# A change to a kernel

A Trainium2 kernel in Tile for eight cores. Each change is traced through the code before it is run; then its result is given, and at the end why.

## The inputs

From the reference program:

~~~python
kernel_name = 'mk_seq_postln_d1_jaxref_r8_f10af3'
~~~

The reference program's inputs, by name, type and shape, before any split over the cores:

~~~text
L0_attn_x: bfloat16 [4, 512, 128]
L0_attn_W_qkv: bfloat16 [384, 128]
L0_attn_W_out: bfloat16 [128, 128]
L0_ffn_gate_w: bfloat16 [64, 128]
L0_ffn_gate_bias: bfloat16 [64]
L0_ffn_Wg: bfloat16 [64, 88, 128]
L0_ffn_Wu: bfloat16 [64, 88, 128]
L0_ffn_Wd: bfloat16 [64, 128, 88]
L0_ffn_Sg: bfloat16 [176, 128]
L0_ffn_Su: bfloat16 [176, 128]
L0_ffn_Sd: bfloat16 [128, 176]
~~~

## The kernel

This version passes the check below.

~~~python
import numpy as np
import ml_dtypes
import concourse.bass as bass
from concourse import mybir
F32 = mybir.dt.float32
BF = mybir.dt.bfloat16
F16 = mybir.dt.float16
ACT = mybir.ActivationFunctionType
ALU = mybir.AluOpType
CORES = ("core_a", "core_b", "hbm")
SC = 0.0625
DEN_MIN = 1e-6 * (8.0 ** 0.5) * SC
def input_shard_spec():
    return {
        "L0_attn_x": (("core_a", "core_b"), None, None),
        "L0_ffn_Wg": (CORES, None, None),
        "L0_ffn_Wu": (CORES, None, None),
        "L0_ffn_Wd": (CORES, None, None),
        "L0_ffn_Sg": (CORES, None),
        "L0_ffn_Su": (CORES, None),
        "L0_ffn_Sd": (None, CORES),
    }
def _tables():
    p = np.arange(128)
    causal = (p[:, None] <= p[None, :]) * SC
    head = (p[:, None] // 8 == np.arange(16)[None, :]) * SC
    blk = np.repeat(head[:, :, None], 9, axis=2).reshape(128, 144)
    jm = (p[:, None] // 8 % 4 == np.arange(4)[None, :]).astype(np.float32)
    fl = np.tile(np.array([[0.0, 1.0]], np.float32), (128, 1))
    c32 = np.concatenate([jm, fl], axis=1).astype(np.float32)
    tab = np.concatenate([causal.astype(np.float16), blk.astype(np.float16),
                          np.ascontiguousarray(c32).view(np.float16)], axis=1)
    e2 = np.zeros((4, 32, 2, 128))
    for k in range(2):
        for r in range(120):
            e2[:, 8 * k + r % 8, k, r] = 1.0
        e2[:, 16, k, 120:] = 1.0
    return np.ascontiguousarray(tab), e2.reshape(128, 256).astype(ml_dtypes.bfloat16)
def kernel(tc, ins, outs):
    nc = tc.nc
    PE, DVE, ACTE, POOL, SP = nc.tensor, nc.vector, nc.scalar, nc.gpsimd, nc.sync
    ins = {k: v[tuple(slice(None) for _ in v.shape)] for k, v in ins.items()}
    out = outs[0][:, :, :]
    tab_np, e2_np = _tables()
    tab_d = nc.inline_tensor(tab_np, "ctab")
    e2_d = nc.inline_tensor(e2_np, "e2tab")
    x_d = ins["L0_attn_x"]
    from contextlib import ExitStack
    with ExitStack() as es:
        cst = es.enter_context(tc.sbuf_pool(name="cst", bufs=1))
        wk = es.enter_context(tc.sbuf_pool(name="wk", bufs=1))
        rot = es.enter_context(tc.sbuf_pool(name="rot", bufs=6))
        ps = es.enter_context(tc.psum_pool(name="ps", bufs=8))
        def bank(dt=F32):
            return ps.tile([128, 512 if dt == F32 else 1024], dt, name="bank", tag="bank")
        wA = wk.tile([128, 8, 768], BF, name="wA")
        wB = wk.tile([128, 8, 768], BF, name="wB")
        wD = wk.tile([128, 8, 768], BF, name="wD")
        every = [wk.tile([32, 8, 256], BF, name=f"every{h}") for h in range(4)]
        cc = es.enter_context(tc.collective(replica_groups=[list(range(8))],
                                            shared_outs=[wA[:], wD[:], wB[:], *(e[:] for e in every)], sems=7))
        es.enter_context(tc.manual_schedule())
        def send(k, dst, src):
            n = cc.remote_dma_broadcast_einops(dst[:], src, remote_sem=cc.sems[k], repeat="R p f -> S p R f")
            cc.wait_inc(cc.sems[k], n, acquire=[dst[:]])
        xs = wk.tile([128, 4, 128], BF, name="xs")
        wq = wk.tile([128, 3, 128], BF, name="wq")
        natG = wk.tile([128, 768], BF, name="natG")
        natU = wk.tile([128, 768], BF, name="natU")
        natD = wk.tile([128, 768], BF, name="natD")
        tab = cst.tile([128, 284], F16, name="tab")
        wo = wk.tile([128, 128], BF, name="wo")
        gw = wk.tile([64, 128], BF, name="gw")
        gbias = cst.tile([128, 64], BF, name="gbias")
        e2 = cst.tile([128, 2, 128], BF, name="e2")
        SP.dma_start(out=xs[:], in_=x_d[0].rearrange("(p c) e -> p c e", p=128))
        ACTE.dma_start(out=wq[:], in_=ins["L0_attn_W_qkv"].rearrange("(o s) e -> o s e", o=128))
        warm = cst.tile([128, 256], BF, name="warm")
        inv = cst.tile([128, 128], BF, name="inv")
        DVE.memset(inv[:], 1.0 / 128.0)
        DVE.memset(warm[:], 1.0)
        DVE.memset(natG[96:128, :], 0.0)
        DVE.memset(natU[96:128, :], 0.0)
        DVE.memset(natD[:], 0.0)
        gu = []
        for nat, w, s in ((natG, "L0_ffn_Wg", "L0_ffn_Sg"), (natU, "L0_ffn_Wu", "L0_ffn_Su")):
            W = ins[w].rearrange("e i h -> e (i h)")
            S = ins[s].rearrange("i h -> (i h)")
            gu.append([(nat[0:112, :], W[:, 0:14 * 768].rearrange("e (i f) -> i e f", i=14)),
                       (nat[112:120, 0:512], W[:, 14 * 768:88 * 128]),
                       (nat[120:123, :], S[0:3 * 768].rearrange("(r f) -> r f", r=3)),
                       (nat[123:124, 0:512], S[3 * 768:22 * 128].rearrange("(r f) -> r f", r=1))])
        def ld(eng, w, k):
            eng.dma_start(out=gu[w][k][0], in_=gu[w][k][1])
        ACTE.dma_start(out=tab[:], in_=tab_d[:, :])
        ACTE.preload_act_table(ACT.Exp)
        ld(SP, 0, 0)
        ld(SP, 1, 0)
        for k in (1, 2, 3):
            ld(SP, 0, k)
            ld(SP, 1, k)
        nD = natD[:].rearrange("h (e i) -> h e i", e=8)
        SP.dma_start(out=nD[:, :, 0:88], in_=ins["L0_ffn_Wd"].rearrange("e h i -> h e i"))
        SP.dma_start(out=nD[:, 0:3, 90:96], in_=ins["L0_ffn_Sd"][:, 0:18].rearrange("h (r t) -> h r t", t=6))
        SP.dma_start(out=nD[:, 3, 90:94], in_=ins["L0_ffn_Sd"][:, 18:22])
        SP.dma_start(out=wo[:], in_=ins["L0_attn_W_out"])
        SP.dma_start(out=gw[:], in_=ins["L0_ffn_gate_w"])
        SP.dma_start(out=gbias[:], in_=ins["L0_ffn_gate_bias"].partition_broadcast(128))
        SP.dma_start(out=e2[:], in_=e2_d[:, :].rearrange("p (k r) -> p k r", k=2))
        idb = cst.tile([128, 128], BF, name="idb")
        idh = cst.tile([128, 128], F16, name="idh")
        idf = cst.tile([128, 128], F32, name="idf")
        neg = cst.tile([128, 128], BF, name="neg")
        def ident(t):
            POOL.memset(t[:], 0.0)
            POOL.affine_select(out=t[:], in_=t[:], compare_op=ALU.not_equal, fill=1.0,
                               base=0, pattern=[[-1, 128]], channel_multiplier=1)
        ident(idb)
        POOL.memset(neg[:], 0.0)
        POOL.affine_select(out=neg[:], in_=neg[:], compare_op=ALU.is_ge, fill=-1.0e30,
                           base=0, pattern=[[1, 128]], channel_multiplier=-1)
        POOL.tensor_copy(idh[:], idb[:])
        ident(idf)
        mone = cst.tile([128, 1], F32, name="mone")
        V = wk.tile([128, 4, 16, 9], F16, name="V")
        DVE.memset(mone[:], -1.0)
        eps = cst.tile([128, 1], F32, name="eps")
        DVE.memset(eps[:], 1e-5)
        DVE.memset(V[:, :, :, 8:9], 1.0)
        half_dv = DVE.partition_id() % 2
        pF = bank()
        def fill(k, w=128):
            for _ in range(k):
                PE.matmul(pF[:, 0:w], lhsT=warm[:, 0:128], rhs=warm[:, 0:w], start=True, stop=True)
        fill(1, 256)
        pq = bank()
        pk = bank()
        for t in (pq, pk):
            PE.matmul(t[:, 0:256], lhsT=inv[:], rhs=warm[:, 0:256], start=True, stop=False)
        pkvs = {}
        for g in (1, 0):
            pkvs[g] = bank()
            PE.matmul(pkvs[g][:].rearrange("p (c s d) -> p c s d", c=2, s=2)[:, :, 0, :], lhsT=inv[:],
                      rhs=warm[:, 0:256].rearrange("p (c d) -> p c d", c=2), start=True, stop=False,
                      skip_group_check=True)
        fill(4)
        wqT = wk.tile([128, 384], BF, name="wqT")
        xo = wk.tile([128, 256], BF, name="xo")
        xp = wk.tile([128, 256], BF, name="xp")
        pb = bank(BF)
        for c in range(4):
            PE.transpose(pb[:, c * 128:(c + 1) * 128], xs[:, c, :], idb[:])
        pbt = pb[:, 0:512].rearrange("p (c t) -> p t c", c=4)
        DVE.tensor_copy(xo[:].rearrange("p (t c) -> p t c", c=4), pbt[:, bass.ds(half_dv * 64, 64), :])
        DVE.tensor_copy(xp[:].rearrange("p (t c) -> p t c", c=4), pbt[:, 0:64, :])
        pb = bank(BF)
        for c in range(3):
            PE.transpose(pb[:, c * 128:(c + 1) * 128], wq[:, c, :], idb[:])
        ACTE.copy(wqT[:].rearrange("p (o s) -> p o s", s=3), pb[:, 0:384].rearrange("p (s o) -> p o s", s=3))
        fill(5)
        PE.matmul(pq[:, 0:256], lhsT=wqT[:, 0:128], rhs=xo[:], start=False, stop=True)
        PE.matmul(pk[:, 0:256], lhsT=wqT[:, 128:256], rhs=xo[:], start=False, stop=True)
        for g in (1, 0):
            for c in range(2):
                lt = (xp, xo)[g][:, c * 128:(c + 1) * 128]
                PE.matmul(pkvs[g][:, c * 256:(c + 1) * 256], lhsT=lt, rhs=wqT[:, 128:384], start=False,
                          stop=(c == 1), skip_group_check=True)
        mines = [wk.tile([128, 768], BF, name=f"mine{k}") for k in range(3)]
        natP = wk.tile([128, 6, 128], BF, name="natP")
        def wtrans(h, ks=range(6), pb=None):
            pb = pb or bank(BF)
            for k in ks:
                if h == 1:
                    src = natP[:, k, :]
                else:
                    t = k % 3 + 3 * (h // 2)
                    src = (natG, natU)[k // 3][:, t * 128:(t + 1) * 128]
                PE.transpose(pb[:, k * 128:(k + 1) * 128], src, idb[:])
            return pb
        neg4 = neg[:].unsqueeze(1).to_broadcast([128, 4, 128])
        sbanks = {}
        def premask(c, r):
            pa = bank()
            PE.matmul(pa[:].rearrange("p (j l) -> p j l", j=4), lhsT=idb[:], rhs=neg4, start=True, stop=False)
            sbanks[c, r] = pa
        premask(0, 1)
        premask(0, 3)
        premask(0, 0)
        pA = wtrans(0)
        flag = cst.tile([128, 1], F32, name="flag")
        smask = cst.tile([128, 288], F16, name="smask")
        jm = tab[:, 272:280].bitcast(F32)
        fl = tab[:, 280:284].bitcast(F32)
        DVE.tensor_copy(flag[:], fl[:, bass.ds(half_dv, 1)])
        DVE.tensor_scalar(smask[:, 0:144], tab[:, 128:272], flag[:], None, op0=ALU.mult)
        DVE.tensor_copy(smask[:, 144:288], tab[:, 128:272])
        qT = wk.tile([128, 256], F16, name="qT")
        kT = wk.tile([128, 256], F16, name="kT")
        eq = wk.tile([128, 256], F32, name="eq")
        ek = wk.tile([128, 256], F32, name="ek")
        qx = wk.tile([128, 4, 256], F16, name="qx")
        Ks = {g: wk.tile([128, 2, 128], F16, name=f"K{g}") for g in range(2)}
        eks = {g: wk.tile([128, 2, 128], F32, name=f"ek{g}") for g in range(2)}
        pvs = {g: pkvs[g][:].rearrange("p (c s d) -> p c s d", c=2, s=2) for g in range(2)}
        ACTE.activation(eq[:], pq[:, 0:256], ACT.Exp, bias=mone[:])
        ACTE.activation(ek[:], pk[:, 0:256], ACT.Exp, bias=mone[:])
        for g in (1, 0):
            ACTE.activation(eks[g][:], pvs[g][:, :, 0, :], ACT.Exp, bias=mone[:])
            ACTE.copy(V[:, 2 * g:2 * g + 2, :, 0:8], pvs[g][:, :, 1, :].rearrange("p c (h d) -> p c h d", h=16))
        DVE.scalar_tensor_tensor(qT[:], eq[:], 1.0, pq[:, 0:256], op0=ALU.min, op1=ALU.max)
        for j in range(4):
            DVE.tensor_scalar(qx[:, j, :], qT[:], jm[:, j:j + 1], None, op0=ALU.mult)
        DVE.scalar_tensor_tensor(kT[:], ek[:], 1.0, pk[:, 0:256], op0=ALU.min, op1=ALU.max)
        for g in (1, 0):
            DVE.scalar_tensor_tensor(Ks[g][:], eks[g][:], 1.0, pvs[g][:, :, 0, :], op0=ALU.min, op1=ALU.max)
        ACTE.copy(mines[0][:], pA[:, 0:768])
        att = [wk.tile([128, 4, 4, 128], F16, name=f"att{c}") for c in range(2)]
        causal4 = tab[:, 0:128].unsqueeze(1).to_broadcast([128, 4, 128])
        def scores(c):
            pas = {}
            for r in range(4):
                on_act = (c, r) in sbanks
                pas[r] = sbanks[c, r] if on_act else bank()
                PE.matmul(pas[r][:].rearrange("p (j l) -> p j l", j=4),
                          lhsT=kT[32 * r:32 * r + 32, c * 128:(c + 1) * 128],
                          rhs=qx[32 * r:32 * r + 32, :, c * 128:(c + 1) * 128], start=not on_act, stop=True)
            return pas
        def mask(c, r, pas):
            pa3 = pas[r][:].rearrange("p (j l) -> p j l", j=4)
            if (c, r) in sbanks:
                ACTE.activation(att[c][:, r], pa3, ACT.Relu, scale=SC)
            else:
                DVE.tensor_tensor(att[c][:, r], pa3, causal4, op=ALU.mult)
        for a in (0, 3):
            POOL.tensor_copy(natP[:, a:a + 3, :].rearrange("h t (i e) -> h t i e", e=8),
                             natD[:].rearrange("h (e i t) -> h t i e", e=8, t=6)[:, a:a + 3])
        fill(3)
        pa0 = scores(0)
        for r in (1, 3, 0, 2):
            mask(0, r, pa0)
        send(0, wA, mines[0][:])
        pS = bank()
        Vf = V[:].rearrange("p c h d -> p c (h d)")
        PE.matmul(pS[:, 0:144], lhsT=Ks[0][:, 0, :], rhs=Vf[:, 0, :], start=True, stop=False, skip_group_check=True)
        PE.matmul(pS[:, 0:144], lhsT=Ks[0][:, 1, :], rhs=Vf[:, 1, :], start=False, stop=False, skip_group_check=True)
        PE.matmul(pS[:, 144:288], lhsT=Ks[1][:, 0, :], rhs=Vf[:, 2, :], start=False, stop=True, skip_group_check=True)
        S = wk.tile([128, 288], F16, name="S")
        DVE.tensor_tensor(S[:], pS[:, 0:288], smask[:], op=ALU.mult)
        fill(4)
        premask(1, 1)
        premask(1, 3)
        premask(1, 0)
        pa1 = scores(1)
        for r in (1, 3, 0, 2):
            mask(1, r, pa1)
        def numer(c):
            pn = bank()
            po = pn[:, 0:144]
            qc = qT[:, c * 128:(c + 1) * 128]
            PE.matmul(po, lhsT=qc, rhs=S[:, 0:144], start=True, stop=False, skip_group_check=True)
            if c == 1:
                PE.matmul(po, lhsT=qc, rhs=S[:, 144:288], start=False, stop=False, skip_group_check=True)
            heads(c, pn, (1, 3, 2))
            return pn, po.rearrange("p (h d) -> p h d", d=9)
        def heads(c, pn, rs):
            for r in rs:
                for h in range(4 * r, 4 * r + 4):
                    PE.matmul(pn[:, h * 9:(h + 1) * 9], lhsT=att[c][:, r, h % 4, :], rhs=V[:, 2 + c, h, :],
                              start=False, stop=(h == 3), skip_group_check=True)
        rden = wk.tile([128, 2, 16], F32, name="rden")
        ao = wk.tile([128, 2, 128], F16, name="ao")
        aoT = wk.tile([128, 2, 128], F16, name="aoT")
        woT = wk.tile([128, 128], F16, name="woT")
        gwT = wk.tile([128, 64], BF, name="gwT")
        x1 = wk.tile([128, 2, 128], F32, name="x1")
        xb = wk.tile([128, 256], F16, name="xb")
        rw = wk.tile([128, 2, 4, 32], BF, name="rw")
        POOL.memset(rw[:], 0.0)
        POOL.memset(rw[:, :, :, 16:17], 1.0)
        mhalf = cst.tile([128, 2], F32, name="mhalf")
        POOL.memset(mhalf[:], -0.5)
        def norm_steps(c, pn):
            return (lambda: DVE.tensor_scalar(rden[:, c], pn[:, :, 8], DEN_MIN, None, op0=ALU.max),
                    lambda: DVE.reciprocal(rden[:, c], rden[:, c]),
                    lambda: DVE.tensor_tensor(ao[:, c].rearrange("p (h d) -> p h d", d=8), pn[:, :, 0:8],
                                              rden[:, c].unsqueeze(2).to_broadcast([128, 16, 8]), op=ALU.mult))
        def ao_transposed(c):
            pt = pns[c][:, 160:224].bitcast(F16)
            PE.transpose(pt, ao[:, c, :], idh[:])
            DVE.tensor_copy(aoT[:, c], pt)
        def out_proj(c):
            py = pns[c][:, 256:384]
            PE.matmul(py, lhsT=xo[:, c * 128:(c + 1) * 128], rhs=idb[:], start=True, stop=False,
                      skip_group_check=True)
            PE.matmul(py, lhsT=aoT[:, c], rhs=woT[:], start=False, stop=True, skip_group_check=True)
            return py
        def ln_steps(y, nm, dst):
            st = wk.tile([128, 6], F32, name=nm + "st")
            mv = wk.tile([128, 2], F32, name=nm + "mv")
            rs = wk.tile([128, 1], F32, name=nm + "rs")
            return (lambda: DVE.bn_stats(st[:], y),
                    lambda: DVE.bn_aggr(mv[:], st[:]),
                    lambda: DVE.tensor_scalar(rs[:], mv[:, 1:2], 1e-5, None, op0=ALU.add),
                    lambda: POOL.tensor_tensor(rs[:], rs[:], mhalf[:, 0:1], op=ALU.pow),
                    lambda: DVE.tensor_scalar(dst, y, mv[:, 0:1], rs[:], op0=ALU.subtract, op1=ALU.mult))
        xl = wk.tile([128, 256], F16, name="xl")
        pfs = {}
        def x1_transposed(c):
            pfs[c] = pns[c][:, 384:512]
            PE.transpose(pfs[c], x1[:, c, :], idf[:])
        def x1_high(c):
            ACTE.copy(xb[:, c * 128:(c + 1) * 128], pfs[c])
        def x1_low(c):
            cv = slice(c * 128, (c + 1) * 128)
            DVE.tensor_tensor(xl[:, cv], pfs[c], xb[:, cv], op=ALU.subtract)
        pns = {}
        pns[0], pn = numer(0)
        heads(0, pns[0], (0,))
        for f in norm_steps(0, pn):
            f()
        gb2 = cst.tile([128, 64], F32, name="gb2")
        DVE.tensor_scalar(gb2[:], gbias[:], 0.5, None, op0=ALU.add)
        pB = wtrans(2)
        PE.transpose(pB[:, 768:896], wo[:], idb[:])
        PE.transpose(pB[:, 896:960], gw[:], idb[0:64, 0:64])
        ACTE.copy(woT[:], pB[:, 768:896])
        ACTE.copy(mines[2][:], pB[:, 0:768])
        send(2, wB, mines[2][:])
        ACTE.copy(gwT[:], pB[:, 896:960])
        pns[1], pn = numer(1)
        ao_transposed(0)
        heads(1, pns[1], (0,))
        pD = wtrans(1)
        ACTE.copy(mines[1][:], pD[:, 0:768])
        ACTE.preload_act_table(ACT.Silu)
        n1 = norm_steps(1, pn)
        py0 = out_proj(0)
        l0 = ln_steps(py0, "n1a", x1[:, 0, :])
        n1[0]()
        n1[1]()
        l0[0]()
        n1[2]()
        l0[1]()
        l0[2]()
        l0[3]()
        fill(3)
        ao_transposed(1)
        l0[4]()
        fill(3)
        py1 = out_proj(1)
        l1 = ln_steps(py1, "n1b", x1[:, 1, :])
        fill(5)
        x1_transposed(0)
        x1_high(0)
        send(1, wD, mines[1][:])
        tiles = [(c, t) for t in range(6) for c in range(8)]
        msq = [wk.tile([128, 4, 256], BF, name=f"ms{q}") for q in range(12)]
        ums = {}
        rwx = wk.tile([128, 8, 256], BF, name="rwx")
        pbs = {}
        CQ = 4
        def half(i):
            q, k = divmod(i, 2)
            if q < CQ:
                return msq[q][:, :, k * 128:(k + 1) * 128]
            return msq[q][:, 2 * k:2 * k + 2, :]
        def flat(i, t):
            return t.rearrange("p (k t) -> p k t", k=4 if i < 2 * CQ else 2)
        def up(i, w):
            pb = pbs["gu"[w], i] = bank()
            q, h = divmod(i, 2)
            if q < CQ:
                todo = [(k, xb[:, h * 128:(h + 1) * 128]) for k in range(4)]
            else:
                todo = [(2 * h + k, xb[:]) for k in range(2)]
            width = 512 // len(todo)
            for j, (k, xr) in enumerate(todo):
                c, t = tiles[4 * q + k]
                W = (wA, wB)[t // 3][:].rearrange("p c (w t r) -> p c w t r", w=2, t=3)
                PE.matmul(pb[:, j * width:(j + 1) * width], lhsT=W[:, c, w, t % 3, :], rhs=xr, start=True, stop=True)
        def silu(i):
            ACTE.activation(half(i), flat(i, pbs["g", i][:]), ACT.Silu)
        def uout(i):
            ums[i] = wk.tile([128, 512], BF, name=f"u{i}")
            ACTE.copy(ums[i][:], pbs["u", i][:])
        def mul(i):
            u = ums[i] if i in ums else pbs["u", i]
            (POOL if KIND[i] == "P" else DVE).tensor_tensor(half(i), half(i), flat(i, u[:]), op=ALU.mult)
        def weigh(q, part, eng):
            c0 = tiles[4 * q][0]
            if part is None:
                v, w = msq[q][:], rwx[:, c0:c0 + 4, :]
            elif q < CQ:
                v, w = half(2 * q + part), rwx[:, c0:c0 + 4, part * 128:(part + 1) * 128]
            else:
                v, w = half(2 * q + part), rwx[:, c0 + 2 * part:c0 + 2 * part + 2, :]
            eng.tensor_tensor(v, v, w, op=ALU.mult)
        def down(i, last):
            for b in range(2):
                for k in range(2):
                    c, t = tiles[2 * i + k]
                    hv = msq[i // 2][:, 2 * (i % 2) + k, :].rearrange("p (t b) -> p b t", b=2)
                    PE.matmul(pbs["O"][:, b * 128:(b + 1) * 128], lhsT=hv[:, b, :],
                              rhs=wD[:, c, t * 128:(t + 1) * 128], start=False,
                              stop=(last and k == 1), skip_group_check=True)
        sc = wk.tile([128, 2, 64], F32, name="sc")
        th = wk.tile([128, 2, 64], F32, name="th")
        sf = wk.tile([128, 2, 64], F32, name="sf")
        m8 = wk.tile([128, 16, 8], F32, name="m8")
        gs = wk.tile([128, 2, 8], F32, name="gs")
        g8 = wk.tile([128, 2, 8], F32, name="g8")
        gr = wk.tile([128, 2, 8], F32, name="gr")
        mk = wk.tile([128, 2, 64], F32, name="mk")
        t8 = wk.tile([128, 2, 8], F32, name="t8")
        tr = wk.tile([128, 2, 64], F32, name="tr")
        sel = wk.tile([128, 2, 64], F32, name="sel")
        ws = wk.tile([128, 2], F32, name="ws")
        rwT = wk.tile([128, 256], BF, name="rwT")
        sfg = sf[:].rearrange("p c (g e) -> p (c g) e", e=8)
        def r_router(c):
            cv = slice(c * 128, (c + 1) * 128)
            for x in (xb, xl):
                PE.matmul(pns[c][:, 0:64], lhsT=x[:, cv], rhs=gwT[:], start=(x is xb), stop=(x is xl),
                          skip_group_check=True)
        def r_tanh(c):
            ACTE.activation(th[:, c, :], pns[c][:, 0:64], ACT.Tanh, scale=0.5)
        def r_resid():
            pbs["O"] = bank()
            for b in range(2):
                PE.matmul(pbs["O"][:, b * 128:(b + 1) * 128], lhsT=xb[:].rearrange("p (t b) -> p b t", b=2)[:, b, :],
                          rhs=idh[:], start=(b == 0), stop=False, skip_group_check=True)
        def r0(c):
            DVE.scalar_tensor_tensor(sf[:, c, :], th[:, c, :], 0.5, gb2[:], op0=ALU.mult, op1=ALU.add)
        def r_sc():
            POOL.tensor_scalar(sc[:], th[:], 0.5, 0.5, op0=ALU.mult, op1=ALU.add)
        def r1(c):
            for g in range(8 * c, 8 * c + 8):
                DVE.max(out=m8[:, g, :], in_=sfg[:, g, :])
        def r2():
            DVE.tensor_tensor(gs[:].rearrange("p c g -> p (c g)"), m8[:, :, 0], m8[:, :, 1], op=ALU.add)
        def r3():
            for c in range(2):
                DVE.max(out=g8[:, c, :], in_=gs[:, c, :])
        def r4():
            DVE.memset(g8[:, :, 4:8], -3.0e38)
            for c in range(2):
                DVE.match_replace(out=gr[:, c, :], in_to_replace=g8[:, c, :], in_values=gs[:, c, :],
                                  imm_value=-1.0e38)
        def r5():
            DVE.scalar_tensor_tensor(mk[:].rearrange("p c (g e) -> p (c g) e", e=8),
                                     gr[:].rearrange("p c g -> p (c g)").unsqueeze(2).to_broadcast([128, 16, 8]),
                                     -1.0e38, sfg, op0=ALU.is_equal, op1=ALU.mult)
        def r6():
            for c in range(2):
                DVE.max(out=t8[:, c, :], in_=mk[:, c, :])
        def r7():
            for c in range(2):
                DVE.match_replace(out=tr[:, c, :], in_to_replace=t8[:, c, :], in_values=mk[:, c, :],
                                  imm_value=-1.0e38)
        def r8():
            for c in range(2):
                DVE.scalar_tensor_tensor(sel[:, c, :], tr[:, c, :], -1.0e38, sc[:, c, :], op0=ALU.is_equal,
                                         op1=ALU.mult, accum_out=ws[:, c:c + 1])
        def r9():
            DVE.tensor_scalar(ws[:], ws[:], 1e-20, None, op0=ALU.add)
        def r10():
            DVE.reciprocal(ws[:], ws[:])
        def r11():
            for c in range(2):
                DVE.tensor_scalar(rw[:, c, :, 0:16], sel[:, c, :].rearrange("p (r j) -> p r j", r=4), ws[:, c:c + 1], 2.5, op0=ALU.mult, op1=ALU.mult)
        def r12():
            pbs["rw"] = bank(BF)
            for c in range(2):
                PE.transpose(pbs["rw"][:, c * 128:(c + 1) * 128], rw[:, c].rearrange("p r j -> p (r j)"), idb[:])
        def r12b():
            DVE.tensor_copy(rwT[:], pbs["rw"][:, 0:256])
        def expand():
            for q in range(4):
                pbs[q] = bank()
            for k in range(2):
                for q in range(4):
                    PE.matmul(pbs[q][:, k * 256:(k + 1) * 256], lhsT=e2[32 * q:32 * q + 32, k, :],
                              rhs=rwT[32 * q:32 * q + 32, :], start=True, stop=True)
        def expand_out(q):
            (ACTE.copy if EXPAND_ON[q] == "A" else DVE.tensor_copy)(
                rwx[:, 2 * q:2 * q + 2, :].rearrange("p c t -> p (c t)"), pbs[q][:])
        KIND = "XPXPPXXXXXXXXDPPDDDDPXDP"
        WEIGH = "NNDMSDNNSDSS"
        EXPAND_ON = "DAAA"
        ORDER = """
bn1 ag1 ep1 g4 xl0 pw1 g6 s4 lg0 g2 ap1 u0 th0 s6 g0 sf0 pf1 ra s2 u6 u4 xb1 u2 m6 s0
u3 u1 v4 xl1 m0 lg1 v1 m4 m2 th1 g1 v3 g5 sf1 s1 g14 rb sc g7 s14 g8 m1 g10 r2 s7 u7 r3
g11 r4 s10 m7 s5 r5 s11 r6 u10 g13 s8 r7 g12 m10 s13 g9 u8 r8 s12 u15 r9 m8 s9 g3 u5 v15
u14 r10 m5 u9 s3 u12 r11 g15 v14 u20 m3 m9 tp s15 u17 rwT u11 v20 m12 g22 m14 v17 m11 e0
s22 u21 x0 x1 m15 u19 g19 x2 h4a u18 g21 h4b x3 h6a resid d8 h2 g18 s21 d9 h1b v18 g23 m21
d5 h1a v19 d12 d4 h0b s19 g17 h10b g20 h3b s18 h5 d3 d21 s20 d2 m18 s17 d11 m19 h7a g16
h7b s23 u16 m17 u22 s16 d15 h9 m20 u13 v16 d14 h3a u23 v13 h8b d18 h0a d19 m16 v23 d17
h10a v22 d6 h8a d7 m13 d20 m23 d16 m22 d0 h6b d1 h11a d10 d13 h11b d22 d23
        """.split()
        steps = dict(sc=r_sc, r2=r2, r3=r3, r4=r4, r5=r5, r6=r6, r7=r7,
                     r8=r8, r9=r9, r10=r10, r11=r11, tp=r12, rwT=r12b, resid=r_resid, e0=expand,
                     bn1=l1[0], ag1=l1[1], ep1=l1[2], pw1=l1[3], ap1=l1[4], pf1=lambda: x1_transposed(1),
                     xb1=lambda: x1_high(1), xl0=lambda: x1_low(0), xl1=lambda: x1_low(1))
        for c in range(2):
            for nm, f in (("lg", r_router), ("th", r_tanh), ("sf", r0), ("r", r1)):
                steps[f"{nm}{'ab'[c] if nm == 'r' else c}"] = lambda f=f, c=c: f(c)
        last_down = [s for s in ORDER if s[0] == "d"][-1]
        for s in ORDER:
            if s in steps:
                steps[s]()
                continue
            k, v = s[0], int(s[1:].rstrip("ab"))
            if k == "F":
                fill(v)
            elif k in "gu":
                up(v, "gu".index(k))
            elif k == "s":
                silu(v)
            elif k == "v":
                uout(v)
            elif k == "m":
                mul(v)
            elif k == "x":
                expand_out(v)
            elif k == "h":
                w = WEIGH[v]
                if s[-1] in "ab":
                    h = "ab".index(s[-1])
                    weigh(v, h, POOL if (w, h) in (("N", 0), ("M", 1)) else DVE)
                else:
                    weigh(v, None, POOL if w == "P" else DVE)
            else:
                down(v, s == last_down)
        fin = wk.tile([128, 2, 128], BF, name="fin")
        yo = [pbs["O"][:, 0:128], pbs["O"][:, 128:256]]
        st = wk.tile([128, 2, 6], F32, name="n2st")
        mv = wk.tile([128, 2, 2], F32, name="n2mv")
        sd = wk.tile([128, 2], F32, name="n2sd")
        ACTE.preload_act_table(ACT.Sqrt)
        for c in range(2):
            DVE.bn_stats(st[:, c, :], yo[c])
        for c in range(2):
            DVE.bn_aggr(mv[:, c, :], st[:, c, :])
        ACTE.activation(sd[:], mv[:, :, 1], ACT.Sqrt, bias=eps[:])
        DVE.reciprocal(sd[:], sd[:])
        for c in range(2):
            DVE.tensor_scalar(fin[:, c, :], yo[c], mv[:, c, 0:1], sd[:, c:c + 1], op0=ALU.subtract, op1=ALU.mult)
        fv = fin[:].rearrange("p c e -> p (c e)")
        of = out.rearrange("b t e -> (b t) e").rearrange("(r p b) e -> p r (b e)", r=8, b=2)
        for h in range(4):
            hp = slice(32 * h, 32 * h + 32)
            send(3 + h, every[h], fv[hp])
            (ACTE if h % 2 else SP).dma_start(out=of[hp], in_=every[h][:])
~~~

## The check

Each version is built for the chip and then run in the instruction-level simulator with its race detector on. The run must end, and the outputs must be finite and agree with the reference within bounds. A version can fail by a data race, a semaphore race, a deadlock, NaN or inf, wrong values, a read of memory that it has not written, or a refusal by the build. The simulator fills memory that was never written with NaN and refuses most reads of bytes that still belong to an earlier tile. Tile gives a tile its slot at its first write; tiles of one tag take their slots in the order in which the code first writes them, while other ready work may be reordered; a deadlock over slots is found when the kernel is built.

## Change 1, to the kernel above

~~~diff
--- before.py
+++ after.py
@@ -484,18 +484,18 @@
         def expand_out(q):
             (ACTE.copy if EXPAND_ON[q] == "A" else DVE.tensor_copy)(
                 rwx[:, 2 * q:2 * q + 2, :].rearrange("p c t -> p (c t)"), pbs[q][:])
-        KIND = "XPXPPXXXXXXXXDPPDDDDPXDP"
-        WEIGH = "NNDMSDNNSDSS"
-        EXPAND_ON = "DAAA"
+        KIND = "XXPPXPXPPXPXDXXDPDDPXDPX"
+        WEIGH = "DMSDDPSMDDSN"
+        EXPAND_ON = "ADDA"
         ORDER = """
-bn1 ag1 ep1 g4 xl0 pw1 g6 s4 lg0 g2 ap1 u0 th0 s6 g0 sf0 pf1 ra s2 u6 u4 xb1 u2 m6 s0
-u3 u1 v4 xl1 m0 lg1 v1 m4 m2 th1 g1 v3 g5 sf1 s1 g14 rb sc g7 s14 g8 m1 g10 r2 s7 u7 r3
-g11 r4 s10 m7 s5 r5 s11 r6 u10 g13 s8 r7 g12 m10 s13 g9 u8 r8 s12 u15 r9 m8 s9 g3 u5 v15
-u14 r10 m5 u9 s3 u12 r11 g15 v14 u20 m3 m9 tp s15 u17 rwT u11 v20 m12 g22 m14 v17 m11 e0
-s22 u21 x0 x1 m15 u19 g19 x2 h4a u18 g21 h4b x3 h6a resid d8 h2 g18 s21 d9 h1b v18 g23 m21
-d5 h1a v19 d12 d4 h0b s19 g17 h10b g20 h3b s18 h5 d3 d21 s20 d2 m18 s17 d11 m19 h7a g16
-h7b s23 u16 m17 u22 s16 d15 h9 m20 u13 v16 d14 h3a u23 v13 h8b d18 h0a d19 m16 v23 d17
-h10a v22 d6 h8a d7 m13 d20 m23 d16 m22 d0 h6b d1 h11a d10 d13 h11b d22 d23
+bn1 ag1 ep1 xl0 pw1 g0 g2 s0 lg0 g4 ap1 u0 th0 s2 u8 sf0 m0 pf1 s4 g6 u2 ra xb1 u4 s6
+u6 u3 xl1 v2 m4 u7 lg1 v8 m2 m6 th1 v7 u1 sf1 g5 v3 rb g7 sc g3 s5 g1 r2 g11 s7 r3 u10 r4
+s1 r5 m7 s11 r6 m1 v10 r7 s3 u5 r8 g10 v5 g9 m3 r9 u11 r10 s10 r11 g8 g13 m11 s9 tp m5 u9
+s13 rwT g20 m9 u13 s8 g16 m10 m13 s20 e0 s16 x1 u18 g17 x0 m8 g23 x2 x3 u20 h6b g18 v18 h5
+u23 h3 s18 resid d13 g19 h2b s17 g21 h0 d7 s23 d6 m20 g22 s21 d1 h1b u19 s19 m23 d10 u15
+v19 h10a d11 h4 v15 u22 m19 u16 s22 u14 m18 d9 h11b v22 g15 h2a u17 v16 h9 g14 m22 d5 v17
+d4 h1a s14 d19 m17 d8 m16 s15 d2 m14 d20 d3 m15 u21 h11a g12 h7a v21 u12 h8 d23 s12 d14
+m21 h7b d0 v12 d16 h10b d22 m12 d17 d21 h6a d18 d15 d12
         """.split()
         steps = dict(sc=r_sc, r2=r2, r3=r3, r4=r4, r5=r5, r6=r6, r7=r7,
                      r8=r8, r9=r9, r10=r10, r11=r11, tp=r12, rwT=r12b, resid=r_resid, e0=expand,
~~~

### Trace

1. The diff has one region, four constants that drive the expert phase.
   - `KIND` picks POOL or DVE for each `mul(i)`. It touches `msq`, the `u{i}` tiles and the u banks.
   - `WEIGH` picks the engine for each weighting and touches `msq` and `rwx`.
   - `EXPAND_ON` becomes "ADDA". It touches `pbs[0..3]` and `rwx`.
   - `ORDER` reorders every step. It touches the "bank" tag (8 slots), `xb`, `xl`, `pns`, `rw`, `rwT`, `msq` and `pbs["O"]`. No shape or semaphore changes.

2. `KIND`: does any POOL multiply read PSUM? `mul` uses `ums[i] if i in ums else pbs["u", i]`, so each P index needs its v step first. The new P indices are 2, 3, 5, 7, 8, 10, 16, 19 and 22. The order has v2 before m2, v3 before m3, v5 before m5, v7 before m7, v8 before m8, v10 before m10, v16 before m16, v19 before m19 and v22 before m22. The D indices 12, 15, 17, 18 and 21 also have their v first. The X indices run on DVE with one PSUM input, `u`, beside `half(i)` in SBUF, which the Trainium skill's PSUM page allows. The operands are legal.

3. `WEIGH`: which names go to POOL? P goes there (q=5), N with part 0 and M with part 1. `weigh` reads only `msq` and `rwx`, both SBUF. The split steps are h1, h2, h6, h7, h10 and h11, and each of these appears as both a and b. The others appear whole. No weighting touches PSUM.

4. `EXPAND_ON` "ADDA": x0 and x3 go to ACT, x1 and x2 to DVE. Each copies one whole bank of 512 fp32 into `rwx[:, 2q:2q+2]`. `e0` precedes all four, and every h comes after x3. This is closed.

5. Slots: can the build find a deadlock over the 8 slots? `pns[0]` and `pns[1]` are live on entry (2); `pF` has no later use, since the order has no F step.
   - g0 g2 gives 4, s0 gives 3, g4 and u0 give 5, th0 (last reader of `pns[0]`) gives 4, s2 gives 3, u8 gives 4, m0 gives 3, s4 gives 2, g6 u2 u4 gives 5, s6 gives 4.
   - u6 u3 gives 6, v2 m4 gives 4, u7 gives 5, v8 m6 gives 3, th1 (end of `pns[1]`) gives 2.
   - Middle: v7 gives 1, u1 g5 gives 3, v3 gives 2, g7 g3 gives 4, s5 gives 3, g1 g11 gives 5, s7 u10 s1 gives 4. At `e0`, only g16 is live, so the four expansion banks give 5.
   - Late: at resid g17, g23, u20, u23 and O make 5; g19 makes 6; s17 makes 5; g21 makes 6; s23 and m20 bring it to 4. After that it stays at 5 or fewer down to g12, u12 and the last d.
   
   The peak is 6 of 8, so no first write waits on a later reader.

6. Down steps: does any d read `msq` before its multiply and weighting? For q<4, both d's of the group read all 256 tokens, so both halves are needed. d7 and d6 follow h3 (after m6, m7). d1 follows h0. d5 and d4 follow h2b and h2a. d2 and d3 follow h1b and h1a. For q≥4: d10 follows h5, d13 follows h6b (after m13), d9 and d8 follow h4 (after m8, m9), d19 and d18 follow h9, d14 follows h7a, d23 follows h11b, d16 and d17 follow h8, d22 follows h11a, d21 follows h10b (after m21), d15 follows h7b, and d12, the last, follows h6a (after m12). resid precedes every d. This closes. `last_down` is d12, which takes the stop.

7. Router: ra follows sf0 and rb follows sf1. sc follows both th0 and th1. r2 to r11, tp and rwT are in order, and e0 comes after rwT. xl0 reads `pfs[0]` before lg0, and xl1 comes before lg1. Nothing is out of place there.

8. Reads of `xb`: are the columns that each `up` reads written first? `xb` is `wk.tile([128, 256], F16, name="xb")`, with no memset. Its only writers are `ACTE.copy(xb[:, c * 128:(c + 1) * 128], pfs[c])`: c=0 runs before the loop through `x1_high(0)`, and c=1 runs only at xb1.
   - For i<8, `up` takes `xb[:, h * 128:(h + 1) * 128]`, with h = i % 2. The steps before xb1 are g0 g2 g4 u0 g6 u2, all even, so h=0. They read columns 0 to 127, which are written.
   - For i≥8, q ≥ `CQ` = 4 and the branch is `todo = [(2 * h + k, xb[:]) for k in range(2)]`, all 256 columns.
   - The new order reads "ap1 u0 th0 s2 u8 sf0 m0 pf1 s4 g6 u2 ra xb1". For u8, q=4, h=0, and it runs two matmuls with `rhs=xr` = `xb[:]`, 256 columns wide. At that point pf1, which produces `pfs[1]`, has not run, nor has xb1.

9. Could something delay u8 until xb1? A dependency is drawn to earlier writes of the bytes. xb1 is a later write, so it gives only a write-after-read edge that holds xb1 behind u8. `manual_schedule` and the in-order PE queue put u8 ahead of pf1 as well, since pf1 is a PE transpose written later. The second-half columns are therefore always read before their only write. `wk` has bufs=1 and this name is used once, so no earlier iteration filled them. In the old order the first steps with i≥8 (g14, g8, g10) came after xb1.

10. Consequence: `xb[:, 128:256]` holds the simulator's fill when u8 streams it. The bank's columns 128 to 255 and 384 to 511 take it, v8 copies it to `u8`, and m8 carries it into `msq[4]`, then to O through d8 and d9. It is on every schedule.

11. Weighing: steps 2 to 7 leave no fault of legality, slots or ordering. The one fault is u8's read of the never-written half of `xb`, certain whatever the timing. The NaN downstream of it would be its effect, so the forecast is a failure by reading unwritten memory.

Verdict before the run: it reads memory that it has not written, or goes out of bounds (chance of passing: 3 in 100).

### Result

The version read memory that it had not written, or went out of bounds.

~~~text
concourse.bass_interp.WorkerFailure: Worker process crashed during simulation: 1 (exit code 1), 3 (exit code 1), 4 (exit code 1), 5 (exit code 1), 6 (exit code 1), 7 (exit code 1), 8 (exit code 1)
Worker 1 raised RuntimeError: Attempt to read data for sbuf tensor xb_314 (id: 59) accessed memory that's partially uninitialized
(The other workers' errors are in this exception's `raised`, and on stderr.)
~~~

## Trying a fix

Step 8 found this: worker 1's `xb_314` (id 59) is `xb`, whose columns 128 to 255 `u8` reads before `xb1` writes them. The repair must supply that write first. Moving only `u8` just behind `xb1`, before `v8`, does so.

~~~diff
--- before.py
+++ after.py
@@ -489,5 +489,5 @@
         EXPAND_ON = "ADDA"
         ORDER = """
-bn1 ag1 ep1 xl0 pw1 g0 g2 s0 lg0 g4 ap1 u0 th0 s2 u8 sf0 m0 pf1 s4 g6 u2 ra xb1 u4 s6
+bn1 ag1 ep1 xl0 pw1 g0 g2 s0 lg0 g4 ap1 u0 th0 s2 sf0 m0 pf1 s4 g6 u2 ra xb1 u8 u4 s6
 u6 u3 xl1 v2 m4 u7 lg1 v8 m2 m6 th1 v7 u1 sf1 g5 v3 rb g7 sc g3 s5 g1 r2 g11 s7 r3 u10 r4
 s1 r5 m7 s11 r6 m1 v10 r7 s3 u5 r8 g10 v5 g9 m3 r9 u11 r10 s10 r11 g8 g13 m11 s9 tp m5 u9
~~~

Before `xb1` only even steps below 8 remain, and they read columns 0 to 127. `u8` now follows both writes of `xb` and still precedes `v8`. Recounted live banks peak at 6 of 8, at `u3` and again late, so no slot deadlock is expected. Every multiply follows its silu and copy, and every down step its weighting. The remaining risk is a fault that the stopped run hid, and it looks small. Chance of passing: 95 in 100.

The patched version passed the check.

The pass confirms that moving `u8` behind `xb1` cures the fault, and it bears out the forecast that no hidden one would show; it was not run on a chip. The patch adds the order that the read needs. It keeps `KIND`, `WEIGH` and `EXPAND_ON` of the change and gives up the early place of `u8` ahead of `pf1`. Moving `pf1` and `xb1` ahead of `u8` would also serve, since `ap1` already precedes both.

## Why change 1 failed

The rule comes from the `else` branch of `up`: a step with i≥8 takes all 256 columns, so it needs both `x1_high` copies. Before the change, `ORDER` protected these lines, since its first such step, g14, follows xb1. A chip would be harmed: by the Trainium skill's PSUM page MATMULs start and complete in program order, so u8 would multiply leftover SBUF bytes.

The trace in hindsight. The forecast was right. Step 8 decided it: it paired the `else` branch of `up` with the two writers of `xb` and found u8 ahead of pf1 and xb1.

Step 10 has one false detail, "then to O through d8 and d9". `half(8)` is `msq[4][:, 0:2, :]`. `down(9)` reads `2 * (i % 2) + k`, that is entries 2 and 3, filled by g9 and u9, both after xb1. Only d8 would carry u8's bad half.

The slot counts of step 5 (5 at `e0`, peak 6) and the P indices of step 2 recount correctly. The failing run settles that the read itself is refused before any NaN reaches an output. It reached simulation, so the build found no deadlock over slots, as step 5 concluded. The patched version then ran to the end with agreeing outputs, so the rest of the order, weighting and down steps included, holds as steps 6 and 7 have it. Neither run tests the single counts of step 5.

To carry over. When a step list is reordered, check for each moved step which columns its index branch reads: here `up(i)` with i≥8 takes all of `xb`, so it must follow both half writes, while smaller even i needs only the first.
